# A change to a kernel

A Trainium2 kernel in Tile for eight cores. Each change is traced through the code before it is run; then its result is given, and at the end why.

## The inputs

The reference program's inputs, by name, type and shape, before any split over the cores:

~~~text
L0_attn_x: bfloat16 [1, 2048, 256]
L0_attn_w_qkv: bfloat16 [768, 256]
L0_attn_w_out: bfloat16 [256, 256]
L0_ffn_rg_w: bfloat16 [16, 256]
L0_ffn_ru_w: bfloat16 [16, 256]
L0_ffn_extra_scale: bfloat16 [16]
L0_ffn_extra_bias: bfloat16 [16]
L0_ffn_Wg: bfloat16 [16, 176, 256]
L0_ffn_Wu: bfloat16 [16, 176, 256]
L0_ffn_Wd: bfloat16 [16, 256, 176]
L0_ffn_Sg: bfloat16 [352, 256]
L0_ffn_Su: bfloat16 [352, 256]
L0_ffn_Sd: bfloat16 [256, 352]
L0_c: bfloat16 [1, 256]
L0_wmod: bfloat16 [256, 1536]
~~~

## The kernel

This version passes the check below. Lines that stand in the diff are not repeated here, as marked.

~~~python
import numpy as np
import ml_dtypes
from contextlib import ExitStack
from concourse import mybir
import concourse.bass as bass
BF = mybir.dt.bfloat16
F32 = mybir.dt.float32
AF = mybir.ActivationFunctionType
ALU = mybir.AluOpType
AX = mybir.AxisListType
NEG = -1.0e30
def input_shard_spec():
    return {}
def _tables():
    qa = np.arange(64)[:, None]
    ka = np.arange(128)[None, :]
    ok = (ka >= qa) & (ka <= qa + 64)
    std = np.where(ok, 0.0, NEG).astype(np.float32)
    first = np.where(ok & (ka >= 64), 0.0, NEG).astype(np.float32)
    tab = np.zeros((8, 128, 256), np.float32)
    for r in range(8):
        f = first if r == 0 else std
        tab[r, :, 0:128] = np.eye(128)
        tab[r, :, 128:192] = f.T
        tab[r, :, 192:256] = std.T
    p = np.arange(128)
    small = np.zeros((128, 18), np.float32)
    small[:, 0] = (p % 32) < 16
    small[:, 1] = (p % 32) >= 16
    small[:, 2:18] = np.arange(16)[None, :]
    exp16 = (np.arange(128)[None, :] // 8 == np.arange(16)[:, None]).astype(np.float32)
    return tab.astype(ml_dtypes.bfloat16), small, exp16.astype(ml_dtypes.bfloat16)
def kernel(tc, ins, outs):
    nc = tc.nc
    x = ins["L0_attn_x"]
    tab_np, small_np, exp_np = _tables()
    tab = nc.inline_tensor(tab_np, name="c_tab")
    small = nc.inline_tensor(small_np, name="c_small")
    exp16 = nc.inline_tensor(exp_np, name="c_exp16")
    with ExitStack() as es:
        es.enter_context(nc.allow_non_contiguous_dma(reason="weights in reduced layouts"))
        cst = es.enter_context(tc.tile_pool(name="cst", bufs=1))
        wk = es.enter_context(tc.tile_pool(name="wk", bufs=3))
        ps = es.enter_context(tc.tile_pool(name="ps", bufs=4, space=bass.MemoryType.PSUM))
        def bank(dt=F32, tag="b"):
            n = 512 if dt == F32 else 1024
            return ps.tile([128, n], dt, tag=tag, name="b" + tag)
        def ct(shape, dt, name):
            return cst.tile(shape, dt, name=name)
        pid = nc.sync.partition_id()
        xo = ct([128, 2, 256], BF, "xo")
        nc.sync.dma_start(out=xo[:], in_=x[0, bass.ds(pid * 256, 256), :].rearrange("(n p) d -> p n d", p=128))
        xh = ct([64, 256], BF, "xh")
        nc.sync.dma_start(out=xh[:], in_=x[0, bass.ds((pid * 256 + 1984) % 2048, 64), :])
        ctab = ct([128, 256], BF, "ctab")
        nc.sync.dma_start(out=ctab[:], in_=tab[bass.ds(pid, 1), :, :].rearrange("o p f -> (o p) f"))
        wm3 = ins["L0_wmod"][:, :].rearrange("(k p) f -> p k f", p=128)
# ... lines 58 to 71 stand in the diff
        for hh in range(2):
            for q in range(8):
                nc.sync.dma_start(
                    out=wd[hh][q:128:8, :, :], in_=ins["L0_ffn_Wd"][:, 128 * hh : 128 * hh + 128, 22 * q : 22 * q + 22]
                )
# ... lines 77 to 82 stand in the diff
        cc = ct([128, 2], BF, "cc")
        nc.scalar.dma_start(out=cc[:], in_=ins["L0_c"][0, :].rearrange("(k p) -> p k", p=128))
        nc.scalar.dma_start(out=wmod[:, :, 0:512], in_=wm3[:, :, 0:512])
        nc.scalar.preload_act_table_set("natural_log_exp_and_others")
        csm = ct([128, 18], F32, "csm")
        nc.gpsimd.dma_start(out=csm[:], in_=small[:, :])
        cex = ct([16, 128], BF, "cex")
        nc.gpsimd.dma_start(out=cex[:], in_=exp16[:, :])
        bias_sb = ct([128, 16], BF, "bias_sb")
# ... lines 92 to 97 stand in the diff
        warm = ct([128, 512], BF, "warm")
        nc.vector.memset(warm[:], 0.0)
        epsc = ct([128, 1], F32, "epsc")
        nc.vector.memset(epsc[:], 1e-5)
        mv = ct([128, 3, 2], F32, "mv")
        nc.vector.memset(mv[:], 1.0)
        ones = ct([128, 128], F32, "ones")
        nc.vector.memset(ones[:], 1.0)
        va = ct([128, 4, 16, 17], BF, "va")
        nc.gpsimd.memset(va[:], 1.0)
        def warm_up(n, rhs):
            pw = bank()
            for _ in range(n):
                nc.tensor.matmul(pw[:, 0 : rhs.shape[-1]], lhsT=warm[:, 0:128], rhs=rhs, start=True, stop=True)
        warm_up(8, warm[:])
        th = ct([128, 2], F32, "th")
        nc.scalar.activation(out=th[:], in_=cc[:], func=AF.Exp, scale=-1.0)
        s2 = ct([128, 2], F32, "s2")
        nc.vector.tensor_scalar(out=s2[:], in0=th[:], scalar1=1.0, scalar2=None, op0=ALU.add)
        nc.vector.reciprocal(out=s2[:], in_=s2[:])
        sc = ct([128, 2], BF, "sc")
        nc.vector.tensor_tensor(out=sc[:], in0=s2[:], in1=cc[:], op=ALU.mult)
        def mod_cols(js, tag):
            pm = bank(tag=tag)
            for n, j in enumerate(js):
                for k in range(2):
                    for kk in range(2):
                        nc.tensor.matmul(
                            pm[:, 2 * n + k : 2 * n + k + 1],
                            lhsT=wmod[:, kk, 256 * j + 128 * k : 256 * j + 128 * k + 128],
                            rhs=sc[:, kk : kk + 1],
                            start=(kk == 0),
                            stop=(kk == 1),
                        )
            return pm
        pmA = mod_cols((0, 1), "b")
        st = ct([128, 3, 6], F32, "st")
        rs = ct([128, 3], F32, "rs")
        lnv = ct([128, 3], F32, "lnv")
        srcs = [(xo[:, 0, :], 128), (xo[:, 1, :], 128), (xh[:], 64)]
        for n, (s_, np_) in enumerate(srcs):
            nc.vector.bn_stats(out=st[:np_, n, :], in_=s_)
        for n, (s_, np_) in enumerate(srcs):
            nc.vector.bn_aggr(out=mv[:np_, n, :], in_=st[:np_, n, :])
        modA = ct([128, 4], F32, "modA")
        nc.vector.tensor_copy(out=modA[:, 0:2], in_=pmA[:, 0:2])
        nc.vector.tensor_scalar(out=modA[:, 2:4], in0=pmA[:, 2:4], scalar1=1.0, scalar2=None, op0=ALU.add)
        nc.scalar.activation(out=lnv[:], in_=mv[:, :, 1], func=AF.Ln, bias=epsc[:])
        nc.scalar.activation(out=rs[:], in_=lnv[:], func=AF.Exp, scale=-0.5)
        xn = ct([128, 3, 256], BF, "xn")
        nmr = ct([128, 1], F32, "nmr")
        nc.vector.scalar_tensor_tensor(out=nmr[:], in0=mv[:, 1, 0:1], scalar=-1.0, in1=rs[:, 1:2], op0=ALU.mult, op1=ALU.mult)
        nc.scalar.activation(out=xn[:, 1, :], in_=xo[:, 1, :], func=AF.Identity, scale=rs[:, 1:2], bias=nmr[:])
        for n in (0, 2):
            s_, np_ = srcs[n]
# ... lines 153 to 166 stand in the diff
        def score_masks(cp):
            pbs[cp] = [bank(tag="sb"[cp]) for _ in range(4)]
            for g in range(4):
                nc.tensor.matmul(
                    pbs[cp][g][:].rearrange("p (s n q) -> p s n q", s=2, n=4),
                    lhsT=ident,
                    rhs=masks[cp].unsqueeze(2).to_broadcast([128, 2, 4, 64]),
                    start=True,
                    stop=False,
                    skip_group_check=True,
                )
        score_masks(0)
        hT = ct([128, 2, 320], BF, "hT")
        ptrs = [bank(BF) for _ in range(2)]
        for n in (0, 1):
            for k in range(2):
                nc.tensor.transpose(out=ptrs[k][:, 64 + 128 * n : 192 + 128 * n], in_=xn[:, n, 128 * k : 128 * k + 128], identity=ident)
        for k in range(2):
            nc.tensor.transpose(out=ptrs[k][:, 0:64], in_=xn[0:64, 2, 128 * k : 128 * k + 128], identity=ident[0:64, 0:64])
        nc.vector.tensor_scalar(
            out=hT[:, 0, :], in0=ptrs[0][:, 0:320], scalar1=modA[:, 2:3], scalar2=modA[:, 0:1], op0=ALU.mult, op1=ALU.add
        )
        nc.scalar.activation(out=hT[:, 1, :], in_=ptrs[1][:, 0:320], func=AF.Identity, scale=modA[:, 3:4], bias=modA[:, 1:2])
        kT = ct([128, 2, 320], BF, "kT")
        qP = ct([128, 2, 2, 256], BF, "qP")
        pk = [None, None]
        pq = [None, None]
        for m in range(2):
            pk[m] = bank()
            pq[m] = bank()
            for k in range(2):
                nc.tensor.matmul(
                    pk[m][:, 0:320], lhsT=wqkv[:, k, 256 + 128 * m : 384 + 128 * m], rhs=hT[:, k, :], start=(k == 0), stop=(k == 1)
                )
            for k in range(2):
                nc.tensor.matmul(
                    pq[m][:, 0:256], lhsT=wqkv[:, k, 128 * m : 128 * m + 128], rhs=hT[:, k, 64:320], start=(k == 0), stop=(k == 1)
                )
        nc.vector.tensor_copy(out=kT[:, 0, :], in_=pk[0][:, 0:320])
        nc.scalar.activation(out=qP[:, 0, 0, :], in_=pq[0][:, 0:256], func=AF.Copy, scale=even)
        nc.scalar.activation(out=qP[:, 0, 1, :], in_=pq[0][:, 0:256], func=AF.Copy, scale=odd)
        nc.vector.tensor_tensor(
            out=qP[:, 1],
            in0=pq[1][:, 0:256].unsqueeze(1).to_broadcast([128, 2, 256]),
            in1=csm[:, 0:2].unsqueeze(2).to_broadcast([128, 2, 256]),
            op=ALU.mult,
        )
        nc.scalar.copy(out=kT[:, 1, :], in_=pk[1][:, 0:320])
        def filler(n):
            pf = bank()
            for _ in range(n):
                nc.tensor.matmul(pf[:], lhsT=warm[:, 0:128], rhs=warm[:], start=True, stop=True)
        def scores(cp):
            for m in range(2):
                for s in range(2):
                    c = 2 * cp + s
                    for g in range(4):
                        pb5 = pbs[cp][g][:].rearrange("p (s m a q) -> p s m a q", s=2, m=2, a=2)
                        nc.tensor.matmul(
                            pb5[:, s, m],
                            lhsT=kT[32 * g : 32 * g + 32, m, 64 * c : 64 * c + 128],
                            rhs=qP[32 * g : 32 * g + 32, m, :, 64 * c : 64 * c + 64],
                            start=False,
                            stop=(m == 1 and s == 1),
                            skip_group_check=True,
                        )
            for g in range(4):
                nc.scalar.activation(out=pTs[cp][:, g].rearrange("p s m a q -> p (s m a q)"), in_=pbs[cp][g][:], func=AF.Exp, scale=0.25)
        def values(vp):
            if True:
                pv = bank(tag="s")
                for s in range(2):
                    c = 2 * vp + s
                    for k in range(2):
                        nc.tensor.matmul(
                            pv[:, 256 * s : 256 * s + 256],
                            lhsT=hT[:, k, 64 * c : 64 * c + 128],
                            rhs=wqkv[:, k, 512:768],
                            start=(k == 0),
                            stop=(k == 1),
                        )
                nc.vector.tensor_copy(
                    out=va[:, 2 * vp : 2 * vp + 2, :, 0:16], in_=pv[:].rearrange("p (s h d) -> p s h d", s=2, h=16)
                )
        pos = [None, None]
        def weighted(cp):
            pos[cp] = bank(tag="s")
            po3 = pos[cp][:, 0:272].rearrange("p (h d) -> p h d", h=16)
            for g in range(4):
                for m in range(2):
                    for a in range(2):
                        h = 8 * m + 2 * g + a
                        for s in range(2):
                            nc.tensor.matmul(
                                po3[64 * s : 64 * s + 64, h, :],
                                lhsT=pTs[cp][:, g, s, m, a, :],
                                rhs=va[:, 2 * cp + s, h, :],
                                start=True,
# ... lines 265 to 296 stand in the diff
        on = ct([128, 2, 256], BF, "on")
        yn = ct([128, 2, 256], BF, "yn")
        rc = ct([128, 2, 16], F32, "rc")
        st2 = ct([128, 2, 6], F32, "st2")
        mv2 = ct([128, 2, 2], F32, "mv2")
        ve2 = ct([128, 2], F32, "ve2")
        r2_ = ct([128, 2], F32, "r2_")
        nm2 = ct([128, 2], F32, "nm2")
        paos = [None, None]
        def normalise(n):
            po3 = pos[n][:, 0:272].rearrange("p (h d) -> p h d", h=16)
            nc.vector.reciprocal(out=rc[:, n, :], in_=po3[:, :, 16])
            nc.vector.tensor_tensor(
                out=on[:, n, :].rearrange("p (h d) -> p h d", h=16),
                in0=po3[:, :, 0:16],
# ... lines 312 to 325 stand in the diff
            nc.vector.bn_stats(out=st2[:, n, :], in_=paos[n][:, 0:256])
            nc.vector.bn_aggr(out=mv2[:, n, :], in_=st2[:, n, :])
            nc.scalar.activation(out=ve2[:, n : n + 1], in_=mv2[:, n, 1:2], func=AF.Ln, bias=epsc[:])
            nc.scalar.activation(out=r2_[:, n : n + 1], in_=ve2[:, n : n + 1], func=AF.Exp, scale=-0.5)
        def norm2(n):
            nc.vector.scalar_tensor_tensor(
                out=nm2[:, n : n + 1], in0=mv2[:, n, 0:1], scalar=-1.0, in1=r2_[:, n : n + 1], op0=ALU.mult, op1=ALU.mult
            )
            nc.vector.tensor_scalar(
                out=yn[:, n, 0:128],
                in0=paos[n][:, 0:128],
                scalar1=mv2[:, n, 0:1],
                scalar2=r2_[:, n : n + 1],
                op0=ALU.subtract,
                op1=ALU.mult,
            )
            nc.scalar.activation(
                out=yn[:, n, 128:256], in_=paos[n][:, 128:256], func=AF.Identity, scale=r2_[:, n : n + 1], bias=nm2[:, n : n + 1]
            )
# ... lines 345 to 352 stand in the diff
                scalar1=modB[:, 2:3],
                scalar2=modB[:, 0:1],
                op0=ALU.mult,
                op1=ALU.add,
            )
# ... lines 358 to 419 stand in the diff
            nc.scalar.copy(out=x2[:, n, :], in_=paos[n][:, 0:256])
        gs = ct([128, 2, 16], F32, "gs")
        nc.vector.tensor_copy(out=gs[:], in_=pr4[:, :, 0, :])
        nc.vector.tensor_scalar(out=rt[:], in0=rt[:], scalar1=1.0, scalar2=None, op0=ALU.add)
        ug = ct([128, 2, 16], F32, "ug")
        nc.vector.tensor_tensor(out=ug[:], in0=pr4[:, :, 1, :], in1=gs[:], op=ALU.mult)
        nc.vector.reciprocal(out=rt[:], in_=rt[:])
        r2 = ct([128, 2, 16], F32, "r2")
        nc.vector.tensor_tensor(out=r2[:], in0=rt[:], in1=ug[:], op=ALU.mult)
        rm = ct([128, 2], F32, "rm")
        nc.vector.tensor_reduce(out=rm[:], in_=r2[:], axis=AX.X, op=ALU.max, apply_absolute_value=True, negate=True)
        r3 = ct([128, 2, 16], F32, "r3")
        nc.vector.scalar_tensor_tensor(out=r3[:], in0=r2[:], scalar=-1.0, in1=r2[:], op0=ALU.mult, op1=ALU.max)
        r5 = ct([128, 2, 16], F32, "r5")
        for n in range(2):
# ... lines 435 to 480 stand in the diff
        nc.vector.reciprocal(out=rinv[:], in_=rsum[:])
        prob = ct([128, 2, 16], F32, "prob")
        nc.vector.tensor_tensor(out=prob[:], in0=r5[:], in1=rinv[:].unsqueeze(2).to_broadcast([128, 2, 16]), op=ALU.mult)
        bia = ct([128, 2, 16], F32, "bia")
        nc.vector.tensor_tensor(out=bia[:], in0=prob[:], in1=bias_sb[:].unsqueeze(1).to_broadcast([128, 2, 16]), op=ALU.add)
        og = ct([128, 2, 16], F32, "og")
        nc.gpsimd.tensor_tensor(out=og[:], in0=prob[:], in1=scale_sb[:].unsqueeze(1).to_broadcast([128, 2, 16]), op=ALU.mult)
        nc.gpsimd.tensor_scalar(out=og[:], in0=og[:], scalar1=1.0, scalar2=None, op0=ALU.add)
        mx = ct([128, 2, 8], F32, "mx")
        ix = ct([128, 2, 8], mybir.dt.uint32, "ix")
        idxf = ct([128, 2, 8], F32, "idxf")
        for n in range(2):
# ... lines 493 to 502 stand in the diff
                in0=iota.unsqueeze(2).to_broadcast([128, 16, 4]),
# ... lines 504 to 544 stand in the diff
                    py[:, 0:128],
                    lhsT=hS[0:w, k3, 128 * n : 128 * n + 128],
                    rhs=sd[0:w, k3, 128 * hh : 128 * hh + 128],
                    start=(k3 == 0),
# ... lines 549 to 568 stand in the diff
~~~

## The check

Each version is built for the chip and then run in the instruction-level simulator with its race detector on. The run must end, and the outputs must be finite and agree with the reference within bounds. A version can fail by a data race, a semaphore race, a deadlock, NaN or inf, wrong values, a read of memory that it has not written, or a refusal by the build. The simulator fills memory that was never written with NaN and refuses most reads of bytes that still belong to an earlier tile. Tile gives a tile its slot at its first write; tiles of one tag take their slots in the order in which the code first writes them, while other ready work may be reordered; a deadlock over slots is found when the kernel is built.

## Change 1, to the kernel above

~~~diff
--- before.py
+++ after.py
@@ -58,14 +58,15 @@
         wmod = ct([128, 2, 1536], BF, "wmod")
         wqkv = ct([128, 2, 768], BF, "wqkv")
         nc.sync.dma_start_transpose(out=wqkv[:], in_=ins["L0_attn_w_qkv"][:, :])
+        nc.sync.dma_start(out=wmod[:, :, 512:1280], in_=wm3[:, :, 512:1280])
+        wgT = ct([128, 2, 2816], BF, "wgT")
+        nc.sync.dma_start_transpose(out=wgT[:], in_=ins["L0_ffn_Wg"][:, :, :].rearrange("e i h -> (e i) h"))
+        wuT = ct([128, 2, 2816], BF, "wuT")
+        nc.sync.dma_start_transpose(out=wuT[:], in_=ins["L0_ffn_Wu"][:, :, :].rearrange("e i h -> (e i) h"))
         sg = ct([128, 2, 352], BF, "sg")
         nc.sync.dma_start_transpose(out=sg[:], in_=ins["L0_ffn_Sg"][:, :])
         su = ct([128, 2, 352], BF, "su")
         nc.sync.dma_start_transpose(out=su[:], in_=ins["L0_ffn_Su"][:, :])
-        wgT = ct([128, 2, 2816], BF, "wgT")
-        nc.sync.dma_start_transpose(out=wgT[:], in_=ins["L0_ffn_Wg"][:, :, :].rearrange("e i h -> (e i) h"))
-        wuT = ct([128, 2, 2816], BF, "wuT")
-        nc.sync.dma_start_transpose(out=wuT[:], in_=ins["L0_ffn_Wu"][:, :, :].rearrange("e i h -> (e i) h"))
         sd = ct([128, 3, 256], BF, "sd")
         sd_cols = [(0, 0), (1, 128), (2, 224)]
         wd = [ct([128, 128, 22], BF, f"wd{hh}") for hh in range(2)]
@@ -77,6 +78,8 @@
                 if q in (2, 5, 7) and hh == 0:
                     k, c0 = sd_cols.pop(0)
                     nc.sync.dma_start_transpose(out=sd[:, k : k + 1, :], in_=ins["L0_ffn_Sd"][:, c0 : c0 + 128])
+            if hh == 0:
+                nc.sync.dma_start(out=wmod[:, :, 1280:1536], in_=wm3[:, :, 1280:1536])
         ident = ctab[:, 0:128]
         masks = [ctab[:, 128:256].rearrange("p (s q) -> p s q", s=2), ctab[:, 192:256].unsqueeze(1).to_broadcast([128, 2, 64])]
         es.enter_context(tc.manual_schedule(engines={mybir.EngineType.PE, mybir.EngineType.Activation, mybir.EngineType.DVE, mybir.EngineType.Pool}))
@@ -92,6 +95,11 @@
         nc.gpsimd.dma_start(out=bias_sb[:], in_=ins["L0_ffn_extra_bias"][:].unsqueeze(0).to_broadcast([128, 16]))
         scale_sb = ct([128, 16], BF, "scale_sb")
         nc.gpsimd.dma_start(out=scale_sb[:], in_=ins["L0_ffn_extra_scale"][:].unsqueeze(0).to_broadcast([128, 16]))
+        won = ct([128, 2, 256], BF, "won")
+        nc.gpsimd.dma_start(out=won[:], in_=ins["L0_attn_w_out"][:, :].rearrange("(b p) i -> p b i", p=128))
+        rn = ct([32, 256], BF, "rn")
+        nc.gpsimd.dma_start(out=rn[0:16, :], in_=ins["L0_ffn_rg_w"][:, :])
+        nc.gpsimd.dma_start(out=rn[16:32, :], in_=ins["L0_ffn_ru_w"][:, :])
         even = csm[:, 0:1]
         odd = csm[:, 1:2]
         iota = csm[:, 2:18]
@@ -153,14 +161,6 @@
             nc.vector.tensor_scalar(
                 out=xn[:np_, n, :], in0=s_, scalar1=mv[:np_, n, 0:1], scalar2=rs[:np_, n : n + 1], op0=ALU.subtract, op1=ALU.mult
             )
-        gate = ct([128, 3], F32, "gate")
-        nc.gpsimd.tensor_copy(out=gate[:], in_=rs[:])
-        nc.gpsimd.dma_start(out=wmod[:, :, 512:1536], in_=wm3[:, :, 512:1536])
-        won = ct([128, 2, 256], BF, "won")
-        nc.gpsimd.dma_start(out=won[:], in_=ins["L0_attn_w_out"][:, :].rearrange("(b p) i -> p b i", p=128))
-        rn = ct([32, 256], BF, "rn")
-        nc.gpsimd.dma_start(out=rn[0:16, :], in_=ins["L0_ffn_rg_w"][:, :])
-        nc.gpsimd.dma_start(out=rn[16:32, :], in_=ins["L0_ffn_ru_w"][:, :])
         warm_up(3, xo[:].rearrange("p n d -> p (n d)"))
         pTs = [ct([128, 4, 2, 2, 2, 64], BF, f"pT{cp}") for cp in range(2)]
         pbs = [None, None]
@@ -265,32 +265,40 @@
                                 stop=True,
                                 skip_group_check=True,
                             )
+        values(0)
         scores(0)
-        pmB = mod_cols((3, 4, 2, 5), "s")
-        modB = ct([128, 8], F32, "modB")
-        nc.vector.tensor_copy(out=modB[:], in_=pmB[:, 0:8])
+        pmB = mod_cols((3, 4, 2), "b")
+        modB = ct([128, 6], F32, "modB")
+        nc.vector.tensor_copy(out=modB[:], in_=pmB[:, 0:6])
         nc.vector.tensor_scalar(out=modB[:, 2:4], in0=pmB[:, 2:4], scalar1=1.0, scalar2=None, op0=ALU.add)
-        gr = modB[:, 4:8]
-        sgn = ct([128, 4], F32, "sgn")
-        nc.gpsimd.tensor_scalar(out=sgn[:], in0=gr, scalar1=0.0, scalar2=None, op0=ALU.is_ge)
-        low = ct([128, 4], F32, "low")
-        nc.gpsimd.tensor_scalar(out=low[:], in0=gr, scalar1=-0.25, scalar2=None, op0=ALU.min)
-        gcol = ct([128, 4], F32, "gcol")
-        nc.gpsimd.tensor_scalar(out=gcol[:], in0=gr, scalar1=0.25, scalar2=None, op0=ALU.max)
-        nc.gpsimd.tensor_tensor(out=gcol[:], in0=gcol[:], in1=low[:], op=ALU.subtract)
-        nc.gpsimd.tensor_tensor(out=gcol[:], in0=gcol[:], in1=sgn[:], op=ALU.mult)
-        nc.gpsimd.tensor_tensor(out=gcol[:], in0=gcol[:], in1=low[:], op=ALU.add)
-        gdiag = ct([128, 2, 128], F32, "gdiag")
-        for k in range(2):
-            nc.gpsimd.tensor_scalar(out=gdiag[:, k, :], in0=ident, scalar1=gcol[:, 2 + k : 3 + k], scalar2=None, op0=ALU.mult)
+        def gate_cols(gr, name):
+            sgn = ct([128, 2], F32, name + "s")
+            nc.gpsimd.tensor_scalar(out=sgn[:], in0=gr, scalar1=0.0, scalar2=None, op0=ALU.is_ge)
+            low = ct([128, 2], F32, name + "l")
+            nc.gpsimd.tensor_scalar(out=low[:], in0=gr, scalar1=-0.25, scalar2=None, op0=ALU.min)
+            gcol = ct([128, 2], F32, name)
+            nc.gpsimd.tensor_scalar(out=gcol[:], in0=gr, scalar1=0.25, scalar2=None, op0=ALU.max)
+            nc.gpsimd.tensor_tensor(out=gcol[:], in0=gcol[:], in1=low[:], op=ALU.subtract)
+            nc.gpsimd.tensor_tensor(out=gcol[:], in0=gcol[:], in1=sgn[:], op=ALU.mult)
+            nc.gpsimd.tensor_tensor(out=gcol[:], in0=gcol[:], in1=low[:], op=ALU.add)
+            return gcol
+        ga = gate_cols(modB[:, 4:6], "ga")
         score_masks(1)
         scores(1)
-        values(0)
         wos = ct([128, 2, 256], BF, "wos")
         for b in range(2):
-            nc.vector.tensor_scalar(out=wos[:, b, :], in0=won[:, b, :], scalar1=gcol[:, b : b + 1], scalar2=None, op0=ALU.mult)
+            nc.vector.tensor_scalar(out=wos[:, b, :], in0=won[:, b, :], scalar1=ga[:, b : b + 1], scalar2=None, op0=ALU.mult)
         values(1)
-        filler(2)
+        weighted(0)
+        pwo = bank(BF, tag="s")
+        for k in range(2):
+            for b in range(2):
+                nc.tensor.transpose(
+                    out=pwo[:, 256 * k + 128 * b : 256 * k + 128 * b + 128], in_=wos[:, b, 128 * k : 128 * k + 128], identity=ident
+                )
+        prw = bank(BF, tag="s")
+        for k in range(2):
+            nc.tensor.transpose(out=prw[:, 32 * k : 32 * k + 32], in_=rn[:, 128 * k : 128 * k + 128], identity=ident[0:32, 0:32])
         x2 = ct([128, 2, 256], F32, "x2")
         oT = ct([128, 2, 256], BF, "oT")
         gT = ct([128, 2, 256], BF, "gT")
@@ -312,14 +320,14 @@
                 in1=rc[:, n, :].unsqueeze(2).to_broadcast([128, 16, 16]),
                 op=ALU.mult,
             )
-        def project_a(n):
+        def flip(n):
             pot = bank(BF, tag="s")
             for k in range(2):
                 nc.tensor.transpose(out=pot[:, 128 * k : 128 * k + 128], in_=on[:, n, 128 * k : 128 * k + 128], identity=ident)
-            nc.vector.tensor_copy(out=oT[:, :, 128 * n : 128 * n + 128], in_=pot[:, 0:256].rearrange("p (k t) -> p k t", k=2))
             paos[n] = bank(tag="s")
             nc.tensor.matmul(paos[n][:, 0:256], lhsT=ident, rhs=xo[:, n, :], start=True, stop=False)
-        def project_b(n):
+            nc.vector.tensor_copy(out=oT[:, :, 128 * n : 128 * n + 128], in_=pot[:, 0:256].rearrange("p (k t) -> p k t", k=2))
+        def project(n):
             for k in range(2):
                 nc.tensor.matmul(paos[n][:, 0:256], lhsT=oT[:, k, 128 * n : 128 * n + 128], rhs=woG[:, k, :], start=False, stop=(k == 1))
         def stats2(n):
@@ -345,8 +353,6 @@
             p2 = [bank(BF) for _ in range(2)]
             for k in range(2):
                 nc.tensor.transpose(out=p2[k][:, 0:128], in_=yn[:, n, 128 * k : 128 * k + 128], identity=ident)
-            return p2
-        def norm2_out(n, p2):
             nc.vector.tensor_scalar(
                 out=gT[:, 0, 128 * n : 128 * n + 128],
                 in0=p2[0][:, 0:128],
@@ -358,62 +364,29 @@
             nc.scalar.activation(
                 out=gT[:, 1, 128 * n : 128 * n + 128], in_=p2[1][:, 0:128], func=AF.Identity, scale=modB[:, 3:4], bias=modB[:, 1:2]
             )
-        weighted(0)
-        pwo = bank(BF, tag="s")
-        for k in range(2):
-            for b in range(2):
-                nc.tensor.transpose(
-                    out=pwo[:, 256 * k + 128 * b : 256 * k + 128 * b + 128], in_=wos[:, b, 128 * k : 128 * k + 128], identity=ident
-                )
-        prw = bank(BF, tag="s")
-        for k in range(2):
-            nc.tensor.transpose(out=prw[:, 32 * k : 32 * k + 32], in_=rn[:, 128 * k : 128 * k + 128], identity=ident[0:32, 0:32])
+        normalise(0)
         woG = ct([128, 2, 256], BF, "woG")
-        nc.scalar.copy(out=woG[:].rearrange("p k o -> p (k o)"), in_=pwo[:, 0:512])
+        nc.vector.tensor_copy(out=woG[:].rearrange("p k o -> p (k o)"), in_=pwo[:, 0:512])
+        flip(0)
+        filler(1)
+        project(0)
+        weighted(1)
         rgu = ct([128, 2, 32], BF, "rgu")
         nc.scalar.copy(out=rgu[:].rearrange("p k e -> p (k e)"), in_=prw[:, 0:64])
-        weighted(1)
-        normalise(0)
-        filler(1)
-        project_a(0)
-        project_b(0)
+        stats2(0)
         normalise(1)
-        project_a(1)
-        project_b(1)
-        stats2(0)
+        flip(1)
+        project(1)
+        norm2(0)
         stats2(1)
         filler(3)
-        p20 = norm2(0)
-        p21 = norm2(1)
-        norm2_out(0, p20)
-        norm2_out(1, p21)
-        filler(1)
-        widths = ((0, 128), (128, 96), (224, 128))
-        hS = ct([128, 3, 256], BF, "hS")
-        pr = bank()
+        norm2(1)
+        filler(2)
+        pr = bank(tag="s")
         pr4 = pr[:, 0:64].rearrange("p (n a e) -> p n a e", n=2, a=2)
-        pgs = []
-        def router_scores(n):
+        for n in range(2):
             for k in range(2):
                 nc.tensor.matmul(pr4[:, n], lhsT=gT[:, k, 128 * n : 128 * n + 128], rhs=rgu[:, k, :], start=(k == 0), stop=(k == 1))
-        def shared(n, k3):
-            c0, w = widths[k3]
-            if n == 0:
-                pgs.append(bank(tag="sbs"[k3]))
-            for a, wt in enumerate((sg, su)):
-                for k in range(2):
-                    nc.tensor.matmul(
-                        pgs[k3][0:w, 256 * a + 128 * n : 256 * a + 128 * n + 128],
-                        lhsT=wt[:, k, c0 : c0 + w],
-                        rhs=gT[:, k, 128 * n : 128 * n + 128],
-                        start=(k == 0),
-                        stop=(k == 1),
-                    )
-        router_scores(0)
-        router_scores(1)
-        for k3 in range(3):
-            shared(0, k3)
-            shared(1, k3)
         rt = ct([128, 2, 16], F32, "rt")
         nc.scalar.activation(out=rt[:], in_=pr4[:, :, 0, :], func=AF.Exp, scale=-1.0)
         for n in range(2):
@@ -435,46 +408,78 @@
             nc.scalar.activation(out=r5[:, n, :], in_=r3[:, n, :], func=AF.Exp, bias=rm[:, n : n + 1])
         dum = ct([128, 2], F32, "dum")
         nc.scalar.activation(out=dum[:], in_=r5[:, :, 0], func=AF.Silu)
-        def shared_out(k3):
-            c0, w = widths[k3]
-            ssh = wk.tile([128, 256], BF, tag="ssh", name="ssh")
-            nc.scalar.activation(out=ssh[0:w, :], in_=pgs[k3][0:w, 0:256], func=AF.Silu)
-            nc.vector.tensor_tensor(out=hS[0:w, k3, :], in0=pgs[k3][0:w, 256:512], in1=ssh[0:w, :], op=ALU.mult)
         wg4 = wgT[:].rearrange("p k (r c) -> p k c r", c=22)
         wu4 = wuT[:].rearrange("p k (r c) -> p k c r", c=22)
-        hE = ct([128, 22, 256], BF, "hE")
-        cE = ct([128, 2, 256], BF, "cE")
-        def gate_up(pp):
+        hE = ct([128, 2, 22, 128], BF, "hE")
+        cE = ct([128, 2, 4, 128], BF, "cE")
+        widths = ((0, 128), (128, 96), (224, 128))
+        hS = ct([128, 3, 256], BF, "hS")
+        units = [(0, 4 * i) for i in range(5)] + [(None, 20)] + [(1, 4 * i) for i in range(5)]
+        def unit_view(t, u):
+            n, c0 = units[u]
+            return t[:, n, c0 : c0 + 4, :] if n is not None else t[:, :, 20:22, :]
+        def gate_up(u):
+            n, c0 = units[u]
             pgt = bank(tag="b")
             put = bank(tag="s")
             for pt_, w4 in ((pgt, wg4), (put, wu4)):
-                for s in range(2):
-                    for k in range(2):
-                        nc.tensor.matmul(
-                            pt_[:, 256 * s : 256 * s + 256], lhsT=w4[:, k, 2 * pp + s], rhs=gT[:, k, :], start=(k == 0), stop=(k == 1)
-                        )
+                if n is not None:
+                    for c in range(4):
+                        for k in range(2):
+                            nc.tensor.matmul(
+                                pt_[:, 128 * c : 128 * c + 128],
+                                lhsT=w4[:, k, c0 + c],
+                                rhs=gT[:, k, 128 * n : 128 * n + 128],
+                                start=(k == 0),
+                                stop=(k == 1),
+                            )
+                else:
+                    pv = pt_[:].rearrange("p (n s t) -> p s n t", n=2, s=2)
+                    for s in range(2):
+                        for k in range(2):
+                            nc.tensor.matmul(
+                                pv[:, s],
+                                lhsT=w4[:, k, c0 + s],
+                                rhs=gT[:, k, :].rearrange("p (n t) -> p n t", n=2),
+                                start=(k == 0),
+                                stop=(k == 1),
+                            )
             return pgt, put
-        def take_up(put, eng):
-            ub = wk.tile([128, 512], BF, tag="ub", name="ub")
-            if eng is nc.scalar:
-                nc.scalar.copy(out=ub[:], in_=put[:])
-            else:
-                nc.vector.tensor_copy(out=ub[:], in_=put[:])
-            return ub
         def act_gate(pgt):
             sl = wk.tile([128, 512], BF, tag="sl", name="sl")
             nc.scalar.activation(out=sl[:], in_=pgt[:], func=AF.Silu)
             return sl
-        def hidden(pp, up, sl):
-            nc.vector.tensor_tensor(out=hE[:, 2 * pp : 2 * pp + 2, :].rearrange("p s t -> p (s t)"), in0=up[:], in1=sl[:], op=ALU.mult)
-        def pair(pp):
-            pgt, put = gate_up(pp)
-            sl = act_gate(pgt)
-            hidden(pp, take_up(put, nc.scalar) if pp % 2 == 1 else put, sl)
-        def weigh(pp):
-            v = hE[:, 2 * pp : 2 * pp + 2, :]
-            nc.vector.tensor_tensor(out=v, in0=v, in1=cE[:], op=ALU.mult)
-        (pg0, pu0), (pg1, pu1) = gate_up(0), gate_up(1)
+        def hidden(u, up, sl):
+            if u % 2 == 1:
+                ub = wk.tile([128, 512], BF, tag="ub", name="ub")
+                nc.scalar.copy(out=ub[:], in_=up[:])
+                up = ub
+            a = 4 if units[u][0] is not None else 2
+            up3, sl3 = [v[:].rearrange("p (a c t) -> p a c t", a=512 // (a * 128), c=a) for v in (up, sl)]
+            dst = unit_view(hE, u)
+            if a == 4:
+                up3, sl3 = up3[:, 0], sl3[:, 0]
+            nc.vector.tensor_tensor(out=dst, in0=up3, in1=sl3, op=ALU.mult)
+        def unit(u):
+            pgt, put = gate_up(u)
+            hidden(u, put, act_gate(pgt))
+        def weigh(u):
+            n, _ = units[u]
+            c = cE[:, n] if n is not None else cE[:, :, 0:2, :]
+            v = unit_view(hE, u)
+            nc.vector.tensor_tensor(out=v, in0=v, in1=c, op=ALU.mult)
+        def shared(k3):
+            c0, w = widths[k3]
+            pg = bank(tag="bs"[k3 % 2])
+            for a, wt in enumerate((sg, su)):
+                for k in range(2):
+                    nc.tensor.matmul(
+                        pg[0:w, 256 * a : 256 * a + 256], lhsT=wt[:, k, c0 : c0 + w], rhs=gT[:, k, :], start=(k == 0), stop=(k == 1)
+                    )
+            ssh = wk.tile([128, 256], BF, tag="ssh", name="ssh")
+            nc.scalar.activation(out=ssh[0:w, :], in_=pg[0:w, 0:256], func=AF.Silu)
+            nc.vector.tensor_tensor(out=hS[0:w, k3, :], in0=pg[0:w, 256:512], in1=ssh[0:w, :], op=ALU.mult)
+        first = [gate_up(u) for u in range(3)]
         rsum = ct([128, 2], F32, "rsum")
         nc.vector.tensor_reduce(out=rsum[:], in_=r5[:], axis=AX.X, op=ALU.add)
         rinv = ct([128, 2], F32, "rinv")
@@ -493,10 +498,9 @@
             nc.vector.max(out=mx[:, n, :], in_=bia[:, n, :])
         for n in range(2):
             nc.vector.max_index(out=ix[:, n, :], in_max=mx[:, n, :], in_values=bia[:, n, :])
-        shared_out(0)
         nc.vector.tensor_copy(out=idxf[:], in_=ix[:])
-        shared_out(1)
         eq = ct([128, 2, 16, 4], F32, "eq")
+        hidden(0, first[0][1], act_gate(first[0][0]))
         for n in range(2):
             nc.vector.tensor_tensor(
                 out=eq[:, n],
@@ -504,41 +508,48 @@
                 in1=idxf[:, n, 0:4].unsqueeze(1).to_broadcast([128, 16, 4]),
                 op=ALU.is_equal,
             )
-        shared_out(2)
+        hidden(1, first[1][1], act_gate(first[1][0]))
         msk = ct([128, 2, 16], F32, "msk")
         nc.vector.tensor_reduce(out=msk[:], in_=eq[:], axis=AX.X, op=ALU.add)
-        hidden(0, pu0, act_gate(pg0))
         cf = ct([128, 2, 16], BF, "cf")
         nc.vector.tensor_tensor(out=cf[:], in0=og[:], in1=msk[:], op=ALU.mult)
-        hidden(1, take_up(pu1, nc.scalar), act_gate(pg1))
-        pair(2)
+        hidden(2, first[2][1], act_gate(first[2][0]))
+        unit(3)
+        unit(4)
         pc = bank(BF, tag="b")
         for n in range(2):
             nc.tensor.transpose(out=pc[0:16, 128 * n : 128 * n + 128], in_=cf[:, n, :], identity=ident)
         cT = ct([16, 256], BF, "cT")
         nc.vector.tensor_copy(out=cT[:], in_=pc[0:16, 0:256])
-        pair(3)
-        pe_ = bank(tag="s")
-        for s in range(2):
-            nc.tensor.matmul(pe_[:, 256 * s : 256 * s + 256], lhsT=cex[:], rhs=cT[:], start=True, stop=True)
-        nc.scalar.copy(out=cE[:].rearrange("p s t -> p (s t)"), in_=pe_[:])
-        pair(4)
-        for pp in range(3):
-            weigh(pp)
-        pgb = bank(tag="b")
-        nc.tensor.matmul(pgb[:, 0:256], lhsT=ones[:], rhs=gdiag[:].rearrange("p k d -> p (k d)"), start=True, stop=True)
-        gbB = ct([128, 256], F32, "gbB")
-        nc.scalar.copy(out=gbB[:], in_=pgb[:, 0:256])
-        pair(5)
-        for pp in range(3, 5):
-            weigh(pp)
-        for pp in range(6, 11):
-            pair(pp)
-            weigh(pp - 1)
+        unit(5)
+        for n in range(2):
+            pe_ = bank(tag="s")
+            nc.tensor.matmul(
+                pe_[:].rearrange("p (a t) -> p a t", a=4),
+                lhsT=cex[:],
+                rhs=cT[:, 128 * n : 128 * n + 128].unsqueeze(1).to_broadcast([16, 4, 128]),
+                start=True,
+                stop=True,
+            )
+            nc.scalar.copy(out=cE[:, n].rearrange("p a t -> p (a t)"), in_=pe_[:])
+            unit(6 + n)
+        for u in range(4):
+            weigh(u)
+        unit(8)
+        for u in range(4, 6):
+            weigh(u)
+        for k3 in range(3):
+            shared(k3)
+        unit(9)
+        for u in range(6, 9):
+            weigh(u)
+        unit(10)
+        weigh(9)
         weigh(10)
         ob0 = ct([128, 256], BF, "ob0")
         ob1 = [ct([128, 128], BF, f"ob1{hh}") for hh in range(2)]
-        for hh, n in ((0, 0), (1, 0), (0, 1), (1, 1)):
+        gbB = ct([128, 256], F32, "gbB")
+        def down(hh, n):
             py = bank(tag="bs"[hh])
             for k3, (c0, w) in enumerate(widths):
                 nc.tensor.matmul(
@@ -549,20 +560,39 @@
                     stop=False,
                 )
             for c in range(22):
-                nc.tensor.matmul(py[:, 0:128], lhsT=hE[:, c, 128 * n : 128 * n + 128], rhs=wd[hh][:, :, c], start=False, stop=(c == 21))
+                nc.tensor.matmul(py[:, 0:128], lhsT=hE[:, n, c, :], rhs=wd[hh][:, :, c], start=False, stop=(c == 21))
+            return py
+        def finish(hh, n, py):
             tt = wk.tile([128, 128], F32, tag="tt", name="tt")
             nc.vector.tensor_tensor(out=tt[:], in0=py[:, 0:128], in1=gbB[:, 128 * hh : 128 * hh + 128], op=ALU.mult)
-            nc.vector.tensor_tensor(
-                out=ob0[:, 128 * hh : 128 * hh + 128] if n == 0 else ob1[hh][:], in0=tt[:], in1=x2[:, n, 128 * hh : 128 * hh + 128], op=ALU.add
-            )
+            dst = ob0[:, 128 * hh : 128 * hh + 128] if n == 0 else ob1[hh][:]
+            nc.vector.tensor_tensor(out=dst, in0=tt[:], in1=x2[:, n, 128 * hh : 128 * hh + 128], op=ALU.add)
+        py00 = down(0, 0)
+        pmC = mod_cols((5,), "b")
+        modC = ct([128, 2], F32, "modC")
+        nc.vector.tensor_copy(out=modC[:], in_=pmC[:, 0:2])
+        gb = gate_cols(modC[:], "gb")
+        gdiag = ct([128, 2, 128], F32, "gdiag")
+        for k in range(2):
+            nc.gpsimd.tensor_scalar(out=gdiag[:, k, :], in0=ident, scalar1=gb[:, k : k + 1], scalar2=None, op0=ALU.mult)
+        py01 = down(0, 1)
+        pgb = bank(tag="b")
+        nc.tensor.matmul(pgb[:, 0:256], lhsT=ones[:], rhs=gdiag[:].rearrange("p k d -> p (k d)"), start=True, stop=True)
+        nc.scalar.copy(out=gbB[:], in_=pgb[:, 0:256])
+        finish(0, 0, py00)
+        finish(0, 1, py01)
+        for n in range(2):
+            finish(1, n, down(1, n))
         o4 = outs[0][0].rearrange("(r n p) d -> n p r d", r=8, p=128)
-        pieces = [(ob0, o4[0]), (ob1[0], o4[1][:, :, 0:128]), (ob1[1], o4[1][:, :, 128:256])]
-        every = [ct([128, 8, p.shape[-1]], BF, f"every{i}") for i, (p, _) in enumerate(pieces)]
+        every = [ct([128, 8, 256], BF, f"every{n}") for n in range(2)]
+        sends = [(every[0][:], ob0[:])] + [(every[1][:, :, 128 * hh : 128 * hh + 128], ob1[hh][:]) for hh in range(2)]
         with tc.collective(replica_groups=[list(range(8))], shared_outs=[e[:] for e in every], sems=3) as ccx:
             incs = [
-                ccx.remote_dma_broadcast_einops(e[:], p[:], remote_sem=sem, repeat="R p f -> S p R f")
-                for e, (p, _), sem in zip(every, pieces, ccx.sems)
+                ccx.remote_dma_broadcast_einops(dst, src, remote_sem=sem, repeat="R p f -> S p R f")
+                for (dst, src), sem in zip(sends, ccx.sems)
             ]
-            for e, (_, dst), sem, inc in zip(every, pieces, ccx.sems, incs):
-                ccx.wait_inc(sem, inc, acquire=[e[:]])
-                nc.sync.dma_start(out=dst, in_=e[:])
+            ccx.wait_inc(ccx.sems[0], incs[0], acquire=[every[0][:]])
+            nc.sync.dma_start(out=o4[0], in_=every[0][:])
+            for i in (1, 2):
+                ccx.wait_inc(ccx.sems[i], incs[i], acquire=[sends[i][0]])
+            nc.sync.dma_start(out=o4[1], in_=every[1][:])
~~~

### Trace

1. The hunks in order.
 - Loads: `wmod[:, :, 512:1280]` and `wmod[:, :, 1280:1536]` move to sync. `wgT`/`wuT` go ahead of `sg`/`su`.
 - Pool loads of `won` and `rn` move up; `gate` and its copy go.
 - Attention: `values(0)` now stands before `scores(0)`. `pmB` moves from tag "s" to "b" and loses column 5. `gate_cols` replaces inline gate code. `weighted(0)`, `pwo`, `prw` move up. `filler(2)` goes.
 - `project_a/b` become `flip`/`project`; `norm2` absorbs `norm2_out`; `pr` moves to tag "s".
 - FFN: pairs become eleven units; `hE` is [128,2,22,128], `cE` is [128,2,4,128]; `shared` takes "b","s","b".
 - Tail: `down`/`finish`, a late `mod_cols((5,), "b")`, `gb`, `gdiag`; `every` becomes two tiles with three sends.

2. Loads. Does every column of `wmod` get written before its read? The scalar queue writes 0:512, sync writes 512:1280 and 1280:1536; together that is 0:1536. `mod_cols((3, 4, 2), "b")` reads 512:1280, and `(5,)` reads 1280:1536. Each range has a writer traced earlier, so Tile adds the waits. `won` and `rn` are written under the same names earlier than before. Every transpose stays on the sync queue, so there is still one transposing stream. `gate` has no reader in the printed lines apart from its role in delaying the load. Closed.

3. PSUM pool. `ps` has `bufs=4` and `bank` pads to one bank per tile, so tags "b" and "s" have four slots each, eight banks in all. `es.enter_context(tc.manual_schedule(engines={... PE, ... Activation, ... DVE, ... Pool}))` stands before all compute, so the written order on PE, Activation, DVE and Pool is what the kernel sets.

4. Tag "s", first writes. `score_masks(0)` runs `pbs[cp] = [bank(tag="sb"[cp]) for _ in range(4)]` with cp=0, so the tag is "s". Its loop over g writes all four tiles with `start=True, stop=False`. Slots s0 to s3 are now all taken. Are there readers of `pbs[0]` before `values(0)`? Between them come `ptrs`, `pk`, `pq` (all tag "b"), the evacuations into `hT`, `kT`, `qP`, and function definitions. None of them touches `pbs[0]`.

5. The moved call. The new lines are
 `values(0)`
 `scores(0)`.
 `values(0)` does `pv = bank(tag="s")` and its first matmul (s=0, k=0) writes `pv[:, 0:256]`. This is the fifth "s" tile, so it needs one of s0 to s3 released. A release follows the last accessor of the tile.
 The accessors of `pbs[0][g]` still to come are the matmuls in `scores(0)` with `pb5 = pbs[cp][g][:]...`, and then `nc.scalar.activation(out=pTs[cp][:, g]..., in_=pbs[cp][g][:], func=AF.Exp, scale=0.25)`.
 By hand: s0 is free only after Exp on g=0. That Exp needs the four score matmuls on g=0 (m=0,1; s=0,1). Those stand on PE after the `pv` matmuls. The `pv` matmuls wait for s0. The cycle is PE `pv` → release of `pbs[0][0]` → Activation Exp → PE `scores(0)` → PE `pv`.

6. Is there a way out? Could `pv` use another tag? `values` is printed and unchanged: `pv = bank(tag="s")`. Could `pbs[0]` be on "b"? `"sb"[0]` is "s". Could a fifth slot exist? `bufs=4`; a fifth would also exceed the eight banks with "b" at four.
 Could the scheduler put `scores(0)` first? The score matmuls need no new slot, so free reordering would break the cycle. PE is however among the engines given to `manual_schedule`, whose purpose by its name and argument is to keep the written order there. Its body is not printed, which leaves the only doubt. In the version before, `values(0)` stood after `scores(0)` and `scores(1)`, when all four "s" tiles had been read by Exp, so the question did not arise. This suspicion follows through to a cycle.

7. Remaining "s" order, supposing step 5 were absent. `pv` of `values(1)`, `pos[0]`, `pwo`, `prw` fill the four slots. `flip(0)` needs `pot`, which takes the `pv` slot after its DVE copy. `paos[0]` takes that of `pos[0]`, freed by `normalise(0)`, which precedes it. `weighted(1)` takes `pwo`'s, freed by the `woG` copy. `flip(1)` takes `pot`'s slot and, after the `rgu` copy, `prw`'s. `pr` comes with `paos[0]` and `paos[1]` alive and has a slot. The three `put` tiles of `first` follow the `x2` copies and the `gs`/`ug` reads of `pr`, none of which needs later PE work. Closed.

8. Tag "b". `pmB` comes after the four `pk`/`pq` tiles are evacuated; then `score_masks(1)` takes four "b" slots, and `pmB` is read by the two DVE lines before. `scores(1)` comes directly after, with no "b" tile between. This is the order that step 5 lacks for "s". At the tail `py00`, `pmC`, `py01`, `pgb` are exactly four, and `finish` releases follow. Closed.

9. Shapes of the units. For u=0, `unit_view(hE, 0)` is [128,4,128]; `hidden` uses a=4, giving `a=1, c=4`, then index 0, also [128,4,128]. For u=5, c0=20, `hE[:, :, 20:22, :]` is [128,2,2,128], and a=2 gives `a=2, c=2`; the PSUM layout `(n s t)` agrees. For u=10, n=1 and c0=16 cover 16:20. All 22 chunks of both n are written. `cE[:, :, 0:2, :]` matches u=5. Closed.

10. Operands and accumulation. Pool's compute reads SBUF tiles only, `modB`, `modC` and `ident` among them; PSUM operands are not given to it, as the Trainium skill requires in its PSUM page. `flip` opens `paos[n]` with the residual, `project` adds into the same columns; `paos[0]` has its own bank, so no other group's start clears its bits. Closed.

11. Tail sends. `sends` writes all of `every[0]` and the two column halves of `every[1]`, and the final DMA of `every[1]` follows waits on both `sems[1]` and `sems[2]`. Closed.

12. Weighing. The one fault met is step 5. It arises on every pass through the written order, early in the kernel, and the slot cycle would be found during the build. The doubt is only whether PE's written order is held strictly. The forecast is a deadlock over the "s" slots.

Verdict before the run: it deadlocks (chance of passing: 8 in 100).

### Result

The version deadlocked.

~~~text
concourse.bass_interp.DeadlockException: Deadlock detected!
Tile bs_264 (needed by I-265, InstMatmult from kernel.py::241) is waiting for a slot of tag 's' of pool 'ps' (bufs=4); all of that tag's slots are held by bs_226, bs_227, bs_228, bs_229.
If the tiles on a line above must be live at the same time, raise bufs= for their tag or give some of them another tag.
Core 0, ins I-266, InstMatmult from kernel.py::241 deadlocked waiting for instruction I-265, InstMatmult from kernel.py::241 to start in instruction I-266
Core 0, ins I-267, InstMatmult from kernel.py::241 deadlocked waiting for instruction I-266, InstMatmult from kernel.py::241 to start in instruction I-267
Core 0, ins I-269, InstTensorCopy from kernel.py::248 deadlocked waiting for instruction I-266, InstMatmult from kernel.py::241 to complete in instruction I-269
Core 0, ins I-269, InstTensorCopy from kernel.py::248 deadlocked waiting for instruction I-268, InstMatmult from kernel.py::241 to complete in instruction I-269
Core 0, ins I-270, InstMatmult from kernel.py::225 deadlocked waiting for instruction I-268, InstMatmult from kernel.py::241 to start in instruction I-270
Core 0, ins I-271, InstMatmult from kernel.py::225 deadlocked waiting for instruction I-270, InstMatmult from kernel.py::225 to start in instruction I-271
Core 0, ins I-272, InstMatmult from kernel.py::225 deadlocked waiting for instruction I-271, InstMatmult from kernel.py::225 to start in instruction I-272
Core 0, ins I-273, InstMatmult from kernel.py::225 deadlocked waiting for instruction I-272, InstMatmult from concourse/kernel
~~~

## Trying a fix

Step 5 found it: bs_264 is the `pv` of `values(0)`, held at I-265, and bs_226 to bs_229 are the tiles of `pbs[0]`. The repair must put `scores(0)` and its Exp reads ahead of `pv`, while `values(0)` stays early.

~~~diff
--- before.py
+++ after.py
@@ -266,6 +266,6 @@
                                 skip_group_check=True,
                             )
+        scores(0)
         values(0)
-        scores(0)
         pmB = mod_cols((3, 4, 2), "b")
         modB = ct([128, 6], F32, "modB")
~~~

The score matmuls need no new slot, so the four Exp reads can finish and free tag "s" for `pv`. `pmB` and `score_masks(1)` use tag "b", whose earlier tiles are already evacuated. The recounted "s" order closes through `prw`, `flip`, `pr` and the three `put` tiles. The remaining risk is a fault hidden until now, chiefly in the two sends into column halves of `every[1]` or in left-out lines. Chance of passing: 87 in 100.

The patched version passed the check.

The run confirms that `scores(0)` ahead of `values(0)` ends the slot cycle and that no hidden fault shows in the check; the patched version was not run on a chip. The patch cures the fault for the check. It gives up `values(0)` before the scores, though `values(0)` still stands earlier than in the kernel. "The repair must put" is too strong: any slot for `pv` whose release needs no later PE work would break this cycle, for example one of tag "b", whose earlier tiles are evacuated without `scores(0)`.

## Why change 1 failed

The deciding rule is a slot wait under `bufs=4` with PE in written order. It comes from the code and the message. A tile's slot is released only after its last accessor. When all slots of a tag are held and each holder's last accessor needs PE work still to come, a new tile of that tag cannot be written on PE ahead of all that work.

Before the change `values(0)` followed `scores(0)` and `scores(1)`, so the Exp reads that release the "s" slots waited on nothing behind `pv`.

On a chip. The build stops while the instructions are being ordered, so no program exists and nothing reaches a chip.

The trace in hindsight. The forecast of a deadlock was right. Step 5 decided it, and step 4's list of tag "b" tiles in between agrees with the code.

Step 6 left one doubt, whether PE keeps written order under `manual_schedule`, whose body is not printed. The message settles it for this case: I-266 waits for I-265 to start, and I-270 for I-268. The counts recompute: four slots per tag, eight banks, 22 chunks for both n in step 9, four "b" tiles at the tail in step 8. The trace named no second fault, and the patched version showed none in the check.

To carry over. When a call that takes a new PSUM tile is moved ahead of the call that finishes the current holders of that tag, count the tag's live tiles at the new place and check whether their release needs work queued later on the same in-order engine.
